# A change to a kernel

A Trainium2 kernel in raw Bass. Each change is traced through the code before it is run; then its result is given, and at the end why.

## The inputs

From the reference program:

~~~python
kernel_name = 'mk_flamingo_gated_d2_seqx_r8_3856e9'
~~~

The reference program's inputs, by name, type and shape:

~~~text
x: float32 [4, 256, 256]
ctx_512: float32 [4, 256, 64]
mask_SxS2_bk1: bool [256, 256]
mask_BxS2_bf0: bool [4, 256]
g_xattn: float32 [2]
g_ffn: float32 [2]
L0_xattn_Wq: float32 [64, 64]
L0_xattn_bq: float32 [64]
L0_xattn_Wk: float32 [64, 64]
L0_xattn_bk: float32 [64]
L0_ffn_router_w: float32 [8, 256]
L0_ffn_shared_gate: float32 [176, 256]
L0_ffn_shared_up: float32 [176, 256]
L0_ffn_shared_down: float32 [256, 176]
L0_ffn_w_gate: float32 [8, 176, 256]
L0_ffn_w_up: float32 [8, 176, 256]
L0_ffn_w_down: float32 [8, 256, 176]
L1_xattn_Wq: float32 [2048, 256]
L1_xattn_w_kc_q: float32 [16, 128, 192]
L1_xattn_w_kc_kv: float32 [16, 128, 64]
L1_xattn_W_qr: float32 [16, 192, 64]
L1_xattn_W_kr: float32 [16, 64, 64]
L1_xattn_Wo: float32 [256, 2048]
L1_ffn_Wr: float32 [256, 8]
L1_ffn_Wg: float32 [8, 256, 256]
L1_ffn_Wu: float32 [8, 256, 256]
L1_ffn_Wd: float32 [8, 256, 256]
~~~

## The kernel

This version passes the check below. Parts that the changes do not touch are left out, as marked.

~~~python
from contextlib import ExitStack
import numpy as np
import concourse.bass as bass
from concourse import mybir
ALU = mybir.AluOpType
ACT = mybir.ActivationFunctionType
F32 = mybir.dt.float32
F32R = mybir.dt.float32r
BF16 = mybir.dt.bfloat16
U8 = mybir.dt.uint8
U32 = mybir.dt.uint32
I32 = mybir.dt.int32
AX = mybir.AxisListType
P = 128
B, S, H = 4, 256, 256
T = S // P
HC = H // P
DC = 64
NE = 8
I0 = 176
NH = 16
NP = NH // 2
# ... lines 23 to 31 left out
SORTED = NE + MORE
# ... lines 33 to 35 left out
IP = 192
GU0 = 2 * HC * IP
WE0 = GU0 + 2 * H
J0 = NE + NE // 2
def take(stage, n=1):
    while n != 0:
        if next(stage, "over") == "over":
            assert n is None
            return
        n = n and n - 1
def spread(a, n, b, m):
    for _, s in sorted([((i + 0.5) / n, 0) for i in range(n)] + [((i + 0.5) / m, 1) for i in range(m)]):
        take((a, b)[s])
def run_all(attn0, fold, keys, share, dense0, plan0, tiles0, queries, body, output, ffn1_head, weights, plan, tiles):
    scores, fo, ks, d0, t0, w = attn0(), fold(), keys(), dense0(), tiles0(), weights()
    sh = [share(b) for b in range(B)]
    q, v, o = [queries(b) for b in range(B)], [body(b) for b in range(B)], [output(b) for b in range(B)]
    heads = [ffn1_head(b) for b in range(B)]
    take(scores, 2)
# ... lines 55 to 63 stand in the diff
    take(fo)
    take(scores)
    take(sh[0])
    take(sh[3])
    take(fo)
    take(sh[0])
    take(d0)
    take(sh[0])
    for b in range(1, B):
        take(sh[b])
        take(d0)
        take(fo)
        take(sh[b])
        take(d0)
        take(sh[b])
        take(fo)
        take(d0)
        take(sh[b])
        take(d0)
        take(sh[b], None)
# ... lines 84 to 112 stand in the diff
            spread(v[b], 2, o[b - 1], 3)
            take(v[b])
            take(o[b - 1], None)
            spread(v[b], 3, q[b + 1], 2)
# ... lines 117 to 127 stand in the diff
    take(v[3])
# ... lines 129 to 154 stand in the diff
    take(t, None)
def flamingo(nc, d, out):
    ctx = ExitStack()
    with ctx:
# ... lines 159 to 163 left out
        ident_b = sb("ident_b", [P, P], BF16)
# ... lines 165 to 173 left out
        SG = 2 * I0 + NE
        wr1 = sb("wr1", [P, HC, NE])
        with nc.sbuf_tensor("early_go", [P, 2 * NP * H], F32) as early:
            early_go = early[:, :]
        Go = sb("Go", [P, 2, NP, H], F32R)
# ... lines 179 to 256 left out
        w_kr = folding("w_kr", [P, NP, DC])
# ... lines 258 to 263 left out
        NXIN = 4
        xin = sb("xin", [P, NXIN, H])
# ... lines 266 to 270 left out
        ctxs = passing("ctxs", [P, 2, NP, S], F32R)
        f2s = passing("f2s", [P, 2, HC * S], F32R)
        Qs_odd = passing("Qs_odd", [P, 2, NP, S], F32R)
        Mq = passing("Mq", [P, 2, HC, NH * DC], F32R)
        with nc.sbuf_tensor("over32", [P, 2 * NP * S], F32) as over_q:
            over32 = over_q[:, :]
        Qs = [passing("Qs_even", [P, 2, NP, S], F32R), Qs_odd]
        ex = over32[:, 0:1024].rearrange("p (n t s) -> p n t s", n=2, t=T)
        egh = over32[:, 1024:4096].bitcast(BF16)
        eg, he = (egh[:, n * J0 * S:(n + 1) * J0 * S].rearrange("p (j s) -> p j s", j=J0) for n in range(2))
# ... lines 281 to 285 left out
        th = passing("th", [P, T, I0])
        hs = passing("hs", [P, T, I0])
# ... lines 288 to 292 left out
        gu_all = passing("gu_all", [P, J0 * 2 * S], BF16)
        gu = gu_all[:, :].rearrange("p (j a s) -> p j a s", j=J0, a=2)
        early = gu_all[:, :].bitcast(F32)
        cxT = early[0:DC, 0:1024]
        qkT = early[0:DC, 1024:2048].rearrange("p (n a s) -> p n a s", n=2, a=2)
        mask_u8 = early[:, 2048:2048 + 384].bitcast(U8)
        mask_s = mask_u8[:, 0:512].rearrange("p (t s) -> p t s", t=T)
        mask_k = mask_u8[:, 512:1536].rearrange("p (b s) -> p b s", b=B)
# ... lines 301 to 311 stand in the diff
        gv = sb("gv", [P, 2, H])
        hh = sb("hh", [P, 2, H])
        hTs = sb("hTs", [P, 2, 2, IC * P], F32R)
# ... lines 315 to 326 left out
        bank = [ctx.enter_context(nc.psum_tensor(f"bank{i}", [P, 512], F32)) for i in range(8)]
        def rows(bk):
            return bk[:].rearrange("p (t h) -> p t h", t=T)
# ... lines 330 to 335 left out
        ld_xin = [sem(f"ld_xin_{n}") for n in range(NXIN)]
# ... lines 337 to 342 left out
        S_ = {}
        for n in ("pool_step mask_f mask_sum rstd_ready zero_set dve_step "
                  "rope_step kT_ready k_hi k_split stats_done f0_ready f2_ready f3_ready qk_sb qk_ready s0_ready "
                  "s0_masked max0 exp0 x1_ready x2_ready x3_ready w1_hi w1_lo "
                  "fT0_ready fT2_ready fT3_ready fT0_sb f2_hi f2_lo fT3_sb fTb_ready su_ready gu_ready gu_sb eg_exp eg_ready e1 he_ready "
                  "router_sb router_exp th_ready hs_ready hsT_ready hsT_sb sd_ready xs_ready "
                  "d_ready de_sb cde_ready w_used y_sum e_fold eb_sb f_fold f_sb mt_fold mt_sb m_fold m_hi m_lo g_fold g_hi g_lo act_const "
                  "chosen0_ready rank0_ready slots0_ready table0_ready xT0_ready xT0_sb gu0_ready gu0_sb eg0_exp he0_ready "
                  "hT0_ready hT0_sb eg0_ready e0_inv pad_set d0_ready y0_sb acc0_ready "
                  "q_ready q_hi q_split s_ready m_ready mT_ready mT_sb sT_ready p_ready pv_ready ctx_ready "
                  "cT_ready cT_hi cT_lo o_ready r1_ready chosen_ready rank_ready slots_ready table_ready "
# ... lines 354 to 356 left out
        def done(ins, name, k=1):
            cnt[name] = cnt.get(name, 0) + k
            ins.then_inc(S_[name], k)
        def own(eng, name):
            eng.wait_ge(S_[name], cnt[name])
# ... lines 362 to 370 left out
        def wait_fill0(pe, i):
            if i - 2 >= J0:
                pe.wait_ge(S_["de_sb"], i - 2 - J0 + 1)
# ... lines 374 to 394 left out
                    pe.wait_ge(S_["mT_sb"], pb + 1)
            return bank1(b, i)
        def bank_st(n):
# ... lines 398 to 406 stand in the diff
        def wait_fill_t(pe, kind, i):
            n = FILL_AT[kind, i] - 4
            if n >= 0:
                k, j = FILLS_T[n]
                if k == "x":
                    pe.wait_ge(S_["xT0_sb"], j + 1)
                elif k == "g":
                    pe.wait_ge(S_["gu0_sb"], j + 1)
# ... lines 415 to 418 left out
            return bank_t(kind, i)
        def bank_v(pr):
            return bank[(7, 4)[pr % 2]]
# ... lines 422 to 429 left out
        def m_of(part, pr):
            return Mq[:, part, :, pr * P:(pr + 1) * P]
# ... lines 432 to 462 left out
        def _(sp):
# ... lines 464 to 500 left out
            def load_x0(i):
                if i == 0:
                    sp.wait_ge(S_["e_fold"], NP)
                    sp.wait_ge(scattered, PLACED)
                if i >= NXIN:
                    sp.wait_ge(S_["xT0_ready"], i - NXIN + 1)
                sp.dma_start(xin[:, i % NXIN], xs0[i * P:(i + 1) * P, :]).then_inc(ld_xin[i % NXIN], 16)
            def store_y0(i):
                sp.wait_ge(S_["y0_sb"], i + 1)
                sp.dma_start(ys0[i * P:(i + 1) * P, :], y0[:, i % 2]).then_inc(y_out[i % 2], 16)
            for i in range(NXIN):
                load_x0(i)
            for s in range(SORTED + 3):
                if s >= 3:
                    store_y0(s - 3)
                if s + NXIN < SORTED:
                    load_x0(s + NXIN)
            def load_w1(k):
                e, m = divmod(k, 3)
                if k >= NWIN:
                    sp.wait_ge(S_["w1_lo"], k - NWIN + 1)
                sp.dma_start(w_in[:, k % NWIN].rearrange("p (c i) -> p c i", c=IC),
                             d[("L1_ffn_Wg", "L1_ffn_Wu", "L1_ffn_Wd")[m]][e].rearrange("(c p) i -> p c i", p=P)).then_inc(ld_w1[k % NWIN], 16)
            def load_x(i):
                n = SORTED + i
                if i == 0:
                    sp.wait_ge(scattered, 2 * PLACED)
                if i >= NXIN:
                    sp.wait_ge(S_["xT_ready"], i - NXIN + 1)
                sp.dma_start(xin[:, n % NXIN], xs[i * P:(i + 1) * P, :]).then_inc(ld_xin[n % NXIN], 16)
            def store_y(i):
# ... lines 532 to 547 stand in the diff
                if s + 6 < SORTED:
                    load_x(s + 6)
            ov = out.rearrange("b (t p) h -> p b t h", p=P)
            for t in range(T):
# ... lines 552 to 556 left out
        def _(pool):
# ... lines 558 to 564 left out
            done(pool.tensor_scalar(mask_sf[:], mask_s, MASKED, None, ALU.mult), "mask_f")
            done(pool.tensor_scalar(mask_kf, mask_k, MASKED, None, ALU.mult), "mask_f")
# ... lines 567 to 596 left out
                    for k in range(2):
                        pool.indirect_dma_start(xs0, bass.IndirectOffsetOnAxis(slot0[:, (b - 1) * T + t, k:k + 1], 0),
                                                sort_rows[:, b - 1, t], None).then_inc(scattered, 16)
# ... lines 600 to 608 stand in the diff
                        pool.wait_ge(y_out[par], 16 * ((SORTED + 1 - par) // 2))
                for t in range(T):
                    for k in range(2):
# ... lines 612 to 616 left out
            def scatter():
                pool.wait_ge(S_["slots_ready"], 1)
                pool.wait_ge(zeroed, 32)
                for n in range(NS * T):
                    for k in range(2):
                        pool.indirect_dma_start(xs, bass.IndirectOffsetOnAxis(slot[:, n, k:k + 1], 0),
                                                f3_of(n // T)[:, n % T], None).then_inc(scattered, 16)
# ... lines 624 to 641 left out
            def rotate():
                loaded(pool, "cx")
                h2 = DC // 2
                def tab(w, lo, n):
                    return w[:, None, :, lo:lo + n].to_broadcast([P, B, T, n])
                cv, rv, kvv = (w.rearrange("p (b t) c -> p b t c", b=B) for w in (cx, rot, kv[:]))
                done(pool.memset(kv[:, :, DC:DC + 1], 1.0), "rope_step")
                done(pool.tensor_tensor(rv[:, :, :, 0:h2], cv[:, :, :, h2:DC], tab(sin, 0, h2), ALU.mult), "rope_step")
                done(pool.tensor_tensor(rv[:, :, :, h2:DC], cv[:, :, :, 0:h2], tab(sin, h2, h2), ALU.mult), "rope_step")
                done(pool.tensor_tensor(kvv[:, :, :, 0:DC], cv, tab(cos, 0, DC), ALU.mult), "rope_step")
# ... lines 652 to 671 left out
            rstd_of(0)
            w1_split(0)
            rstd_of(1)
# ... lines 675 to 683 stand in the diff
            gather()
        @block.scalar
        def _(act):
            def attn0():
# ... lines 688 to 690 left out
                done(act.activation(ident_b[:], ident[:], ACT.Copy), "act_const")
                done(act.activation(ident_r[:], ident[:], ACT.Copy), "act_const")
                for n in range(2):
                    done(act.activation(negmT[:, n].rearrange("p (h k) -> p h k", h=2), ident[:, 0:2, None].to_broadcast([P, 2, P]), ACT.Copy),
                         "act_const")
                for b in range(B):
# ... lines 697 to 699 left out
                    for t in range(T):
                        done(act.activation(ex[:, b % 2, t], sc[b % 2][:, t], ACT.Exp, bias=small[:, b % 2, 0, t:t + 1],
# ... lines 702 to 704 left out
            def share(b):
# ... lines 706 to 710 left out
                done(act.activation(flat(fT[:]), bank[0][:], ACT.Copy), "fT0_sb")
                yield
                for t in range(T):
# ... lines 714 to 716 left out
                    done(act.activation(th[:, t], bank[(3, 0)[t]][:, 0:I0], ACT.Tanh, scale=0.5), "th_ready")
                yield
                act.wait_ge(S_["router_sb"], b + 1)
                done(act.activation(el[:], lgm[:], ACT.Exp), "router_exp")
# ... lines 721 to 726 left out
                done(act.activation(hsT[:, 0], bank[0][:, 0:S], ACT.Copy, scale=0.5), "hsT_sb")
# ... lines 728 to 730 left out
            def dense0():
# ... lines 732 to 744 left out
                for n in range(8):
# ... lines 746 to 748 left out
                    done(act.activation(flat(de[:, n % 2]), bank0(J0 + n)[:], ACT.Copy), "de_sb")
# ... lines 750 to 753 left out
            def keys():
                yield
                for n in range(2):
                    act.wait_ge(S_["kT_ready"], n + 1)
                    for lo in (0, DC):
                        done(act.activation(Kh[lo:lo + DC, n * 512:(n + 1) * 512], bank_k(n)[0:DC, :], ACT.Copy), "k_hi")
                    yield
            def fold():
                for s in range(NP + 3):
                    if s < NP:
# ... lines 764 to 766 left out
                        act.activation(ea_s[s % 2], bank[4][:], ACT.Copy)
                        done(act.activation(eb_s[s % 2], bank[5][:, 0:H], ACT.Copy), "eb_sb")
                    if 1 <= s < NP + 1:
# ... lines 770 to 772 left out
                        done(act.activation(f_s[:, (s - 1) % 2], bank[6][:, 0:H], ACT.Copy), "f_sb")
                    if 2 <= s < NP + 2:
# ... lines 775 to 777 left out
                        done(act.activation(mt_s[:, (s - 2) % 2], bank[7][:, 0:H], ACT.Copy), "mt_sb")
                    if s >= 3:
                        act.wait_ge(S_["m_fold"], s - 2)
                        done(act.activation(m_of(0, s - 3), fold_out(), ACT.Copy), "m_hi")
                    yield
                for n in range(4):
# ... lines 784 to 787 left out
                    done(act.activation(flat(Go[:, 0, 2 * n:2 * n + 2]), bank_go(n)[:], ACT.Copy), "g_hi")
                    yield
            def plan0():
# ... lines 791 to 815 stand in the diff
                        done(act.activation(flat(heT0[:, i % 2]), bank_t("h", i)[:, 0:2 * P], ACT.Copy), "hT0_sb")
                    yield
                for _ in range(NS):
                    yield
            def queries(b):
# ... lines 821 to 824 left out
                done(act.activation(f2s[:, 0], bank1(b, 0)[:], ACT.Copy), "f2_hi")
                yield
                for n in range(4):
# ... lines 828 to 830 left out
                    for par in range(2):
                        half = slice(DC * par, DC * par + DC)
                        done(act.activation(flat(Qs[b % 2][half, par, 2 * n:2 * n + 2]), bank1(b, FILL_Q + n)[half, :], ACT.Copy), "q_hi")
                    yield
                for _ in range(NP):
# ... lines 836 to 839 left out
                done(act.activation(negmT[0:NH, b % 2], bank1(b, FILL_MT)[0:NH, 0:S], ACT.Copy), "mT_sb")
                yield
            def body(b):
                if b == 0:
                    act.wait_ge(S_["f_fold"], NP)
                for h in range(NH + 4):
                    if h < NH:
# ... lines 847 to 850 left out
                        done(act.activation(flat(pT[:, n % 3]), bank_st(n)[:], ACT.Exp), "p_ready")
                    if h >= 7 and (h - 7) % 4 == 0:
# ... lines 853 to 856 left out
                        done(act.activation(flat(ctxs[:, 0, 2 * k:2 * k + 2]), bank[0][:], ACT.Copy), "cT_hi")
# ... lines 858 to 919 left out
        PARTS = ((0, 0), (0, 1), (1, 0))
        @block.tensor
        def _(pe):
# ... lines 923 to 989 left out
            def dense0():
                pe.wait_ge(S_["fTb_ready"], 1)
                loaded(pe, "w0_gu")
                for j in range(J0):
                    bk = wait_fill0(pe, j)
# ... lines 995 to 1021 left out
                pe.wait_ge(S_["he_ready"], J0)
                for n in range(8):
                    t, q = n // 4, n % 4
                    bk = wait_fill0(pe, J0 + n)
# ... lines 1026 to 1037 left out
            def keys():
                yield
                pe.wait_ge(S_["rope_step"], 5)
                pe.wait_ge(S_["eb_sb"], NP)
# ... lines 1042 to 1047 left out
            def fold():
# ... lines 1049 to 1081 left out
                def turn(p):
                    pe.wait_ge(S_["mt_sb"], p + 1)
                    pe.wait_ge(S_["eb_sb"], min(p + 4, NP))
# ... lines 1085 to 1100 left out
                for n in range(4):
                    if n == 0:
                        pe.wait_ge(S_["f_sb"], NP)
                    elif n == 1:
                        pe.wait_ge(S_["mt_sb"], NP)
                    elif n == 2:
                        pe.wait_ge(S_["m_lo"], NP)
# ... lines 1108 to 1116 left out
            def places(bk, chosen_of):
                ts = [(b, t) for b in range(NS) for t in range(T)]
                for n, (b, t) in enumerate(ts):
                    pe.matmul(bk[:, 128:128 + NE], perm_c[:, 1], chosen_of[:, b, t], start=(n == 0), stop=(n == len(ts) - 1))
                for n, (b, t) in enumerate(ts):
                    o = bk[:, 64 + n * NE:64 + (n + 1) * NE]
                    for k, (b1, t1) in enumerate(ts[:n]):
# ... lines 1124 to 1132 left out
            def tiles0():
# ... lines 1134 to 1138 left out
                def turn_x(i):
                    pe.wait_ge(ld_xin[i % NXIN], 16 * (i // NXIN + 1))
                    bk = wait_fill_t(pe, "x", i)
                    for c in range(HC):
                        ins = pe.transpose(bk[:, c * P:(c + 1) * P], xin[:, i % NXIN, c * P:(c + 1) * P], ident[:])
                    done(ins, "xT0_ready")
                def gate_up(i):
                    pe.wait_ge(S_["xT0_sb"], i + 1)
                    bk = wait_fill_t(pe, "g", i)
                    for c in range(HC):
                        ins = pe.matmul(bk[:, 0:2 * IP], xT0[:, i % 2, c], weights_of(i, c * 2 * IP, 2 * IP), start=(c == 0), stop=(c == 1))
                    done(ins, "gu0_ready")
# ... lines 1151 to 1159 stand in the diff
                    bk = wait_fill_t(pe, "d", i)
                    for c in range(2):
# ... lines 1162 to 1189 stand in the diff
                else:
# ... lines 1191 to 1206 stand in the diff
                if b == 0:
                    pe.wait_ge(S_["m_lo"], NP)
                transpose_f(wait_fill1(pe, b, 0), f[:, 1], "fT2_ready")
                yield
                pe.wait_ge(S_["f2_lo"], b + 1)
                for n in range(4):
                    bk = wait_fill1(pe, b, FILL_Q + n)
                    for j in range(2):
                        pr = 2 * n + j
                        steps = [(c, pm, pf) for c in range(HC) for pm, pf in PARTS]
                        for k, (c, pm, pf) in enumerate(steps):
                            ins = pe.matmul(bk[:, j * S:(j + 1) * S], Mq[:, pm, c, pr * P:(pr + 1) * P],
# ... lines 1219 to 1223 left out
                for h in range(NH):
                    par, pr = h % 2, h // 2
                    bk = wait_fill1(pe, b, FILL_S + h)
                    pe.wait_ge(S_["q_split"], 8 * b + 2 * (pr // 2 + 1))
                    for t in range(T):
                        ins = pe.matmul(bk[:, t * S:(t + 1) * S], Qs[b % 2][:, par, pr, t * P:(t + 1) * P], Kh[:, b * S:(b + 1) * S],
# ... lines 1230 to 1233 left out
                bk = wait_fill1(pe, b, FILL_MT)
                pe.wait_ge(S_["m_ready"], NH * (b + 1))
                for t in range(T):
                    ins = pe.transpose(bk[0:NH, t * P:(t + 1) * P], negm[:, t], ident[:])
                done(ins, "mT_ready")
                yield
            def body(b):
                def scores_T(h):
                    par, pr = h % 2, h // 2
# ... lines 1243 to 1255 left out
                def values(h):
# ... lines 1257 to 1259 left out
                    if h % 2 == 0 and m >= 2:
                        pe.wait_ge(S_["ctx_ready"], m - 1)
# ... lines 1262 to 1267 left out
                def turn_ctx(k):
                    pe.wait_ge(S_["ctx_ready"], NP * b + 2 * k + 2)
                    if 4 * b + k:
                        pe.wait_ge(S_["cT_lo"], 4 * b + k)
                    else:
                        pe.wait_ge(S_["y0_sb"], SORTED)
                    for j in range(2):
                        for t in range(T):
                            pr = 2 * k + j
# ... lines 1277 to 1288 left out
            def ffn1_head(b):
                bk = bank_head(b)
                yield
                pe.wait_ge(S_["f3_ready"], 2 * (b + 1))
                if b == NS:
                    pe.wait_ge(S_["ctx_ready"], NP * B)
# ... lines 1295 to 1316 left out
            def tiles():
                more = []
                def turn_x(i):
                    n = SORTED + i
                    pe.wait_ge(ld_xin[n % NXIN], 16 * (n // NXIN + 1))
                    if i == 0:
                        pe.wait_ge(S_["cT_lo"], 4 * B)
# ... lines 1324 to 1357 left out
                def turn_h(i):
                    pe.wait_ge(S_["h1_ready"], i + 1)
                    if i < 2:
                        pe.wait_ge(S_["x3_ready"], B)
                    else:
                        pe.wait_ge(S_["hT1_lo"], i - 1)
                    for c in range(IC):
                        ins = pe.transpose(bank_h(i)[:, c * P:(c + 1) * P], hh[:, i % 2, c * P:(c + 1) * P], ident[:])
                    done(ins, "hT1_ready")
                def down(i):
                    pe.wait_ge(S_["hT1_lo"], i + 1)
                    if i >= 2:
                        pe.wait_ge(S_["y_sb"], min(i - 1, SORTED))
                    if i >= SORTED + 2:
                        pe.wait_ge(S_["sum_ready"], i - 1 - SORTED)
                    ps = [(c, ph, pw) for c in range(IC) for ph, pw in PARTS]
                    for k, (c, ph, pw) in enumerate(ps):
                        ins = pe.matmul(bank_d(i)[:, 0:H], hTs[:, i % 2, ph, c * P:(c + 1) * P],
                                        weights_of(i, 2048 + (2 * pw + c) * H, H), start=(k == 0), stop=(k == len(ps) - 1))
                    done(ins, "d1_ready")
# ... lines 1378 to 1393 left out
        def _(dve):
# ... lines 1395 to 1545 left out
            def share(b):
# ... lines 1547 to 1553 left out
                for t in range(T):
# ... lines 1555 to 1557 left out
                    done(dve.scalar_tensor_tensor(hs[:, t], th[:, t], 1.0, bank[(3, 0)[t]][:, I0:2 * I0], ALU.add, ALU.mult), "hs_ready")
                router([bank[(3, 0)[t]][:, 2 * I0:SG] for t in range(T)], b)
# ... lines 1560 to 1566 left out
                done(dve.scalar_tensor_tensor(x[:, b], f[:, 0], tgate[:, 2:3], x[:, b], ALU.mult, ALU.add), "xs_ready")
                yield
            def dense0():
                def weigh_up(j):
                    done(dve.tensor_tensor(he[:, j], eg[:, j], gu[:, j, 1, :], ALU.mult), "he_ready")
                for j in range(J0 + 1):
# ... lines 1573 to 1579 left out
                    if j < J0:
                        yield
                own(dve, "e1")
                weigh_up(J0 - 1)
                yield
                for n in range(8):
# ... lines 1586 to 1589 left out
                    for a in range(2):
                        done(dve.tensor_scalar(cde[:, n % 2, a], de[:, n % 2, a], comb[:, t, 2 * q + a:2 * q + a + 1], None, ALU.mult),
# ... lines 1592 to 1595 left out
                dve.wait_ge(S_["w_used"], 8)
                own(dve, "xs_ready")
                done(dve.scalar_tensor_tensor(x[:, 0], rows(bank[3]), tgate[:, 2:3], x[:, 0], ALU.mult, ALU.add), "x2_ready")
                own(dve, "x2_ready")
# ... lines 1600 to 1605 stand in the diff
                def x_of(i):
                    dve.wait_ge(S_["xT0_ready"], i + 1)
# ... lines 1608 to 1624 stand in the diff
                    yield
                for b in range(1, B):
                    for t in range(T):
                        for k in range(2):
                            n = ((b - 1) * T + t) * 2 + k
                            dve.wait_ge(ld_ga[n % NGA], 16 * (n // NGA + 1))
                            done(dve.tensor_scalar(ga0[:, n % NGA], ga0[:, n % NGA], wk0_f[:, b - 1, t, k:k + 1], None, ALU.mult), "dve_step")
                    own(dve, "dve_step")
                    for k in range(2):
                        for t in range(T):
                            n = ((b - 1) * T + t) * 2 + k
                            done(dve.scalar_tensor_tensor(x[:, b, t], ga0[:, n % NGA], tgate[:, 2:3], x[:, b, t], ALU.mult, ALU.add), "acc0_ready")
# ... lines 1637 to 1639 left out
            def keys():
                yield
                for n in range(2):
                    dve.wait_ge(S_["k_hi"], 2 * n + 2)
                    for lo in (0, DC):
                        done(dve.tensor_tensor(Kl[lo:lo + DC, n * 512:(n + 1) * 512], bank_k(n)[0:DC, :],
                                               Kh[0:DC, n * 512:(n + 1) * 512].bitcast(F32), ALU.subtract), "k_split")
                    yield
            def fold():
                for s in range(NP + 3):
# ... lines 1650 to 1653 left out
                for n in range(4):
                    dve.wait_ge(S_["g_hi"], n + 1)
                    done(dve.tensor_tensor(flat(Go[:, 1, 2 * n:2 * n + 2]), bank_go(n)[:], flat(Go[:, 0, 2 * n:2 * n + 2]).bitcast(F32),
                                           ALU.subtract), "g_lo")
                    yield
            def output(b):
# ... lines 1660 to 1662 left out
                done(dve.scalar_tensor_tensor(x[:, b], rows(bank[3]), tgate[:, 1:2], x[:, b], ALU.mult, ALU.add), "x3_ready")
# ... lines 1664 to 1666 left out
            def queries(b):
# ... lines 1668 to 1674 left out
                for n in range(4):
                    pb = bank1(b, FILL_Q + n)
                    dve.wait_ge(S_["q_hi"], 8 * b + 2 * n + 2)
                    for par in range(2):
                        hi = slice(DC * par, DC * par + DC)
                        lo = slice(DC * (1 - par), DC * (1 - par) + DC)
# ... lines 1681 to 1691 left out
            def body(b):
# ... lines 1693 to 1696 left out
                for h in range(NH + 4):
                    if h >= 3 and h % 2 and h <= NH + 1:
                        pr = (h - 3) // 2
# ... lines 1700 to 1841 left out
def experts0(w_gate, w_up, w_down):
    out = np.zeros((P, NE, WE0), np.float32)
    for c in range(HC):
        for a, w in enumerate((w_gate, w_up)):
            lo = (2 * c + a) * IP
# ... lines 1847 to 1886 left out
~~~

## The check

Each version is built for the chip and then run in the instruction-level simulator with its race detector on. The run must end, and the outputs must be finite and agree with the reference within bounds. A version can fail by a data race, a semaphore race, a deadlock, NaN or inf, wrong values, a read of memory that it has not written, or a refusal by the build. The simulator fills memory that was never written with NaN and refuses most reads of bytes that still belong to an earlier tile.

## Change 1, to the kernel above

~~~diff
--- before.py
+++ after.py
@@ -55,9 +55,9 @@
     take(fo)
     take(sh[0])
     take(scores)
+    take(fo)
     take(sh[0])
     take(sh[1])
-    take(fo)
     take(scores)
     take(sh[0])
     take(sh[2])
@@ -84,29 +84,31 @@
     take(plan0(), None)
     take(fo)
     take(d0)
-    spread(d0, NE, fo, 4)
+    spread(d0, NE, fo, 2)
     take(d0, None)
     take(fo, None)
+    take(q[0], 2)
     take(ks, None)
-    take(q[0], 6)
+    take(q[0], 4)
     take(t0)
     spread(q[0], 8, t0, 10)
     take(q[0], None)
-    spread(t0, SORTED - 7, v[0], 6)
-    take(v[0], 5)
+    spread(t0, SORTED - 6, v[0], 4)
+    take(v[0], 4)
     take(t0)
-    take(v[0], 2)
+    take(v[0])
     take(q[1])
     take(v[0])
     take(q[1])
+    take(v[0])
+    spread(v[0], 4, q[1], 4)
     take(t0)
     spread(v[0], 4, q[1], 4)
-    take(t0)
     take(v[0], None)
-    spread(q[1], 8, o[0], 4)
-    take(q[1], None)
+    spread(q[1], 4, o[0], 3)
     take(t0, None)
     take(o[0], None)
+    take(q[1], None)
     for b in (1, 2):
         take(v[b])
         if b > 1:
@@ -117,11 +119,12 @@
         else:
             spread(v[b], 6, q[b + 1], 2)
         take(heads[b - 1])
-        spread(v[b], 5, q[b + 1], 5)
+        spread(v[b], 2, q[b + 1], 3)
         take(heads[b - 1])
-        spread(v[b], 4, q[b + 1], 5)
+        spread(v[b], 3, q[b + 1], 4)
         take(heads[b - 1], None)
-        spread(v[b], 3, q[b + 1], 3)
+        spread(v[b], 4, q[b + 1], 4)
+        spread(v[b], 3, q[b + 1], 2)
         take(v[b], None)
         take(q[b + 1], None)
         take(w, 1 + b // 2)
@@ -129,26 +132,33 @@
     spread(v[3], 2, o[2], 3)
     take(v[3])
     take(o[2], None)
+    take(w)
     take(v[3])
     take(heads[2])
     take(v[3], 2)
     take(heads[2])
+    take(w)
     take(v[3], 2)
     take(heads[2], None)
     take(v[3])
     take(plan(), None)
-    take(v[3], 3)
     take(w)
+    take(v[3], 4)
+    take(o[3])
+    take(v[3], 2)
+    take(o[3])
+    take(v[3], 2)
+    take(o[3])
     take(v[3], None)
-    take(w, 2)
     take(o[3], None)
     t = tiles()
+    take(t, 3)
+    take(w)
     take(t)
     take(w)
-    take(t)
+    take(t, 2)
     take(heads[3])
     take(t)
-    take(w)
     take(heads[3])
     take(t)
     take(heads[3], None)
@@ -301,11 +311,11 @@
         NGA = 8
         ga0 = gu_all[:, 0:NGA * H].rearrange("p (n h) -> p n h", n=NGA)
         xT0 = gu_all[:, 2048:2560].rearrange("p (n c s) -> p n c s", n=2, c=HC)
-        gu0 = gu_all[:, 2560:3328].rearrange("p (n a i) -> p n a i", n=2, a=2)
-        eg0 = gu_all[:, 3328:3712].rearrange("p (n i) -> p n i", n=2)
-        he0 = gu_all[:, 3712:4224].rearrange("p (n i) -> p n i", n=2)
-        heT0 = gu_all[:, 4224:4736].rearrange("p (n c s) -> p n c s", n=2, c=2)
-        y0 = gu_all[:, 4736:5248].rearrange("p (n h) -> p n h", n=2)
+        gu0 = gu_all[:, 2560:3712].rearrange("p (n a i) -> p n a i", n=3, a=2)
+        eg0 = gu_all[:, 3712:4288].rearrange("p (n i) -> p n i", n=3)
+        he0 = gu_all[:, 4288:5056].rearrange("p (n i) -> p n i", n=3)
+        heT0 = gu_all[:, 5056:5568].rearrange("p (n c s) -> p n c s", n=2, c=2)
+        y0 = gu_all[:, 5568:6080].rearrange("p (n h) -> p n h", n=2)
         layer1.close()
         f3s = sb("f3s", [P, 2, HC * S], F32R)
         gt = sb("gt", [P, 2, H])
@@ -398,9 +408,9 @@
             return bank[1 + n % 2]
         TILE_BANKS = (5, 6, 3, 0)
         FILLS_T = [("x", 0), ("x", 1)]
-        for s_ in range(SORTED + 3):
-            FILLS_T += [("g", s_)] * (s_ < SORTED) + [("d", s_ - 2)] * (2 <= s_ < SORTED + 2)
-            FILLS_T += [("x", s_ + 2)] * (s_ + 2 < SORTED) + [("h", s_ - 1)] * (1 <= s_ < SORTED + 1)
+        for s_ in range(SORTED + 4):
+            FILLS_T += [("g", s_)] * (s_ < SORTED) + [("d", s_ - 3)] * (3 <= s_ < SORTED + 3)
+            FILLS_T += [("x", s_ + 2)] * (s_ + 2 < SORTED) + [("h", s_ - 2)] * (2 <= s_ < SORTED + 2)
         FILL_AT = {k: n for n, k in enumerate(FILLS_T)}
         def bank_t(kind, i):
             return bank[TILE_BANKS[FILL_AT[kind, i] % 4]]
@@ -532,16 +542,12 @@
                 n = SORTED + i
                 sp.wait_ge(S_["y_sb"], i + 1)
                 sp.dma_start(ys[i * P:(i + 1) * P, :], y[:, n % 2]).then_inc(y_out[n % 2], 16)
-            for k in range(13):
+            for k in range(22):
                 load_w1(k)
-            for i in range(NXIN):
+            for i in range(6):
                 load_x(i)
-            for k in range(13, 18):
+            for k in range(22, 3 * NE):
                 load_w1(k)
-            for k in range(18, 3 * NE):
-                load_w1(k)
-                if k in (19, 22):
-                    load_x(NXIN + (k - 19) // 3)
             for s in range(SORTED + 3):
                 if s >= 3:
                     store_y(s - 3)
@@ -600,9 +606,9 @@
             def weigh_up0():
                 for s in range(SORTED):
                     pool.wait_ge(S_["e0_inv"], s + 1)
-                    if s >= 2:
-                        pool.wait_ge(S_["hT0_ready"], s - 1)
-                    done(pool.tensor_tensor(he0[:, s % 2, 0:I0], eg0[:, s % 2, 0:I0], gu0[:, s % 2, 1, 0:I0], ALU.mult), "he0_ready")
+                    if s >= 3:
+                        pool.wait_ge(S_["hT0_ready"], s - 2)
+                    done(pool.tensor_tensor(he0[:, s % 3, 0:I0], eg0[:, s % 3, 0:I0], gu0[:, s % 3, 1, 0:I0], ALU.mult), "he0_ready")
             def gather0(b):
                 if b == 1:
                     for par in range(2):
@@ -675,9 +681,9 @@
             for e in range(1, 3):
                 w1_split(e)
             rstd_of(2)
-            scatter()
             for e in range(3, 6):
                 w1_split(e)
+            scatter()
             rstd_of(3)
             for e in range(6, NE):
                 w1_split(e)
@@ -791,25 +797,25 @@
                 yield
             def tiles0():
                 yield
-                for s in range(SORTED + 3):
+                for s in range(SORTED + 4):
                     if s < SORTED:
                         act.wait_ge(S_["gu0_ready"], s + 1)
-                        if s >= 2:
-                            act.wait_ge(S_["he0_ready"], s - 1)
-                        done(act.activation(gu0[:, s % 2], bank_t("g", s)[:, 0:2 * IP].rearrange("p (a i) -> p a i", a=2), ACT.Copy), "gu0_sb")
-                    if 2 <= s < SORTED + 2:
-                        i = s - 2
+                        if s >= 3:
+                            act.wait_ge(S_["he0_ready"], s - 2)
+                        done(act.activation(gu0[:, s % 3], bank_t("g", s)[:, 0:2 * IP].rearrange("p (a i) -> p a i", a=2), ACT.Copy), "gu0_sb")
+                    if 3 <= s < SORTED + 3:
+                        i = s - 3
                         act.wait_ge(S_["d0_ready"], i + 1)
                         if i >= 2:
                             act.wait_ge(y_out[i % 2], 16 * (i // 2))
                         done(act.activation(y0[:, i % 2], bank_t("d", i)[:, 0:H], ACT.Copy), "y0_sb")
                     if s < SORTED:
                         own(act, "gu0_sb")
-                        done(act.activation(eg0[:, s % 2, 0:I0], gu0[:, s % 2, 0, 0:I0], ACT.Exp, scale=-1.0), "eg0_exp")
+                        done(act.activation(eg0[:, s % 3, 0:I0], gu0[:, s % 3, 0, 0:I0], ACT.Exp, scale=-1.0), "eg0_exp")
                         own(act, "eg0_exp")
-                        done(act.activation(eg0[:, s % 2, 0:I0], eg0[:, s % 2, 0:I0], ACT.Copy, bias=1.0), "eg0_ready")
-                    if 1 <= s < SORTED + 1:
-                        i = s - 1
+                        done(act.activation(eg0[:, s % 3, 0:I0], eg0[:, s % 3, 0:I0], ACT.Copy, bias=1.0), "eg0_ready")
+                    if 2 <= s < SORTED + 2:
+                        i = s - 2
                         act.wait_ge(S_["hT0_ready"], i + 1)
                         if i >= 2:
                             act.wait_ge(S_["d0_ready"], i - 1)
@@ -1151,9 +1157,9 @@
                 def turn_h(i):
                     pe.wait_ge(S_["he0_ready"], i + 1)
                     bk = wait_fill_t(pe, "h", i)
-                    pe.matmul(bk[:, 0:P], he0[:, i % 2, 0:P], ident_b[:], start=True, stop=True)
+                    pe.matmul(bk[:, 0:P], he0[:, i % 3, 0:P], ident_b[:], start=True, stop=True)
                     for lo in (0, DC):
-                        ins = pe.matmul(bk[lo:lo + DC, P:2 * P], he0[:, i % 2, P:IP], ident_b[:], start=True, stop=True)
+                        ins = pe.matmul(bk[lo:lo + DC, P:2 * P], he0[:, i % 3, P:IP], ident_b[:], start=True, stop=True)
                     done(ins, "hT0_ready")
                 def down(i):
                     pe.wait_ge(S_["hT0_sb"], i + 1)
@@ -1162,28 +1168,26 @@
                         ins = pe.matmul(bk[:, 0:H], heT0[:, i % 2, c], weights_of(i, GU0 + c * H, H), start=(c == 0), stop=(c == 1))
                     done(ins, "d0_ready")
                 more.extend(read_table(w_at0, "table0_ready", WE0))
-                pe.wait_ge(S_["pad_set"], 2)
+                pe.wait_ge(S_["pad_set"], 3)
                 pe.wait_ge(S_["g_lo"], 4)
                 pe.wait_ge(S_["k_split"], 4)
                 pe.wait_ge(S_["x2_ready"], 1)
                 turn_x(0)
                 turn_x(1)
                 yield
-                for s in range(SORTED + 3):
+                for s in range(SORTED + 4):
                     if s < SORTED:
                         gate_up(s)
-                    if 2 <= s < SORTED + 2:
-                        down(s - 2)
+                    if 3 <= s < SORTED + 3:
+                        down(s - 3)
                     if s + 2 < SORTED:
                         turn_x(s + 2)
-                    if 1 <= s < SORTED + 1:
-                        turn_h(s - 1)
+                    if 2 <= s < SORTED + 2:
+                        turn_h(s - 2)
                     yield
                 for _ in range(NS):
                     yield
             def output(b):
-                pe.wait_ge(S_["cT_lo"], 4 * (b + 1))
-                pe.wait_ge(S_["ctx_ready"], NP * (b + 1))
                 pe.wait_ge(S_["g_lo"], 4)
                 if b:
                     pe.wait_ge(S_["router_sb"], B + b)
@@ -1191,16 +1195,17 @@
                     pe.wait_ge(S_["y0_sb"], SORTED)
                 if b == B - 1:
                     pe.wait_ge(S_["table_ready"], 1)
-                for n in range(3):
-                    for t, pr in OUTPUT[6 * n:6 * n + 6]:
-                        for k, (pc, pg) in enumerate(PARTS):
-                            ins = pe.matmul(bank[3][:, t * H:(t + 1) * H], ctxs[:, pc, pr, t * P:(t + 1) * P], Go[:, pg, pr],
-                                            start=(pr == 0 and k == 0), stop=(pr == NP - 1 and k == 2))
-                    if n == 2:
+                for n in range(4):
+                    pe.wait_ge(S_["cT_lo"], 4 * b + n + 1)
+                    for pr in (2 * n, 2 * n + 1):
+                        for t in range(T):
+                            for k, (pc, pg) in enumerate(PARTS):
+                                ins = pe.matmul(bank[3][:, t * H:(t + 1) * H], ctxs[:, pc, pr, t * P:(t + 1) * P], Go[:, pg, pr],
+                                                start=(pr == 0 and t == 0 and k == 0), stop=(pr == NP - 1 and t == 1 and k == 2),
+                                                skip_group_check=True)
+                    if n == 3:
                         done(ins, "o_ready")
                     yield
-                yield
-            OUTPUT = [(t, pr) for t in range(T) for pr in range(NP)]
             def queries(b):
                 yield
                 pe.wait_ge(S_["f2_ready"], 2 * (b + 1))
@@ -1600,6 +1605,9 @@
                 later_norm(0)
                 yield
             def plan0():
+                own(dve, "he_ready")
+                for n in range(3):
+                    done(dve.memset(he0[:, n, I0:IP], 0.0), "pad_set")
                 count_places(bank[0], "rank0_ready", onehot0, slot0, "slots0_ready", w_at0, "table0_ready", float(WE0), 0.0)
                 yield
             def tiles0():
@@ -1608,17 +1616,14 @@
                     if i >= 2:
                         dve.wait_ge(S_["gu0_ready"], i - 1)
                     done(dve.tensor_copy(flat(xT0[:, i % 2]), bank_t("x", i)[:, 0:HC * P]), "xT0_sb")
-                dve.wait_ge(S_["he_ready"], J0)
-                for n in range(2):
-                    done(dve.memset(he0[:, n, I0:IP], 0.0), "pad_set")
                 x_of(0)
                 x_of(1)
                 yield
-                for s in range(SORTED + 3):
+                for s in range(SORTED + 4):
                     if s + 2 < SORTED:
                         x_of(s + 2)
                     if s < SORTED:
-                        e = eg0[:, s % 2, 0:I0]
+                        e = eg0[:, s % 3, 0:I0]
                         dve.wait_ge(S_["eg0_ready"], s + 1)
                         with nc.allow_low_precision(reason="the reference rounds each step of this sigmoid to bfloat16"):
                             done(dve.reciprocal(e, e), "e0_inv")
~~~

### Trace

1. Hunks, in order.
 - `run_all`: `fo`, `q[0]`, `t0`, `v`, `q`, `o`, `w`, `heads`, `t` takes reordered.
 - `gu_all` views: `gu0`, `eg0`, `he0` become three slots, `heT0` and `y0` move.
 - `FILLS_T`: `h` lags two steps, `d` lags three; banks 5, 6, 3, 0.
 - SP: `load_w1` 0..21, then `load_x` 0..5, then `load_w1` 22, 23.
 - Pool: `weigh_up0` modulo 3; `scatter()` after splits 3..5.
 - ACT and PE `tiles0`: modulo 3, lags, `pad_set` 3.
 - PE `output`: per-pair `cT_lo` waits, one accumulation start for bank 3.
 - DVE: pad memsets move to `plan0`; `tiles0` has one more step.

2. Views. `gu0` 2560+3·384=3712; `eg0` 3712+3·192=4288; `he0` 4288+3·256=5056; `heT0` to 5568; `y0` to 6080. `gu_all` holds 12·2·256=6144 columns. No overlap, and `ga0` and `xT0` stay below 2560.

3. Does the moved memset hit live `gu`? Pads are columns 4464:4480, 4720:4736, 4976:4992, which lie in `gu` slots j=8 and 9. `own(dve, "he_ready")` waits only for the count issued so far, so the takes of `d0` before `plan0` matter. There is one after `sh[0]` and four for each b in 1..3, thus 13. DVE `dense0` yields after j=0..11 (12 takes); take 13 runs j=12, then `weigh_up(J0 - 1)`, then yields. So all twelve `weigh_up` calls are issued, and the wait is for 12. Every `gu` reader feeding them has finished. The removed `dve.wait_ge(S_["he_ready"], J0)` is replaced on the same queue ahead of `x_of(0)`, and PE's `pad_set` 3 carries it on to the other engines.

4. Slot reuse. ACT writes `gu0[s%3]` after `he0_ready` s-2, meaning Pool's product s-3 finished; that also covers `eg0`. Pool writes `he0[s%3]` after `hT0_ready` s-2, meaning `turn_h(s-3)` has read it. At s=3 both wait for 1. `heT0` keeps two slots, and copy i waits for `d0_ready` i-1. These match modulo 3 and modulo 2.

5. Fills. First ones: x0, x1, g0, x2, g1, x3, g2, x4, h0, g3, d0, x5, h1. PE issues g, d, x, h per step, the same order. h0 (8) follows g1 (4), `gu0_sb` 2; d0 (10) follows g2 (6), `gu0_sb` 3, an early operation of ACT step 2. In the middle, each fill follows the previous one of its kind. At the end, with S=`SORTED`: h(S-4) follows x(S-1), g(S-1) follows h(S-5), h(S-3) follows d(S-5), h(S-2) follows g(S-1), d(S-1) follows d(S-3). Every evacuation sits in an earlier ACT or DVE step.

6. Can the longer pipeline deadlock? PE step s: `down(s-3)` needs h(s-3), copied in ACT step s-1; `turn_h(s-2)` needs Pool s-2, fed from ACT and DVE step s-2. ACT step s waits for d(s-3), issued after g(s) with nothing from ACT step s needed. SP iteration s stores y0(s-3) before loading x0(s+4); PE needs x0(s+4) only in step s+2. The loop closes forward.

7. `turn_ctx(0)` and `output(0)` wait for `y0_sb` `SORTED` on PE's own earlier work. The last `down` is step S+2, take S+4. Takes of `t0`: 1+10+(S-6)=S+5, during which `v[0]` gets at most four. ACT's first context copy is h=7, so `turn_ctx(0)` should not be that early (PE's line is left out). The next `take(t0)` is DVE's b=1 accumulation, before the first `take(q[1])`, so that accumulation is issued before DVE reaches the second batch's queries. The second extra take covers b=2, and `take(t0, None)` covers b=3. That agrees with the added step.

8. `output`. Is accumulation sound with both halves interleaved in bank 3? The start flag is on pr=0, t=0, k=0 only. The Trainium skill's PSUM page says it clears the bits of the whole bank on the quadrants written, so the t=1 half's first matmul overwrites, and later ones add. The halves use disjoint columns, the idiom that page permits. The missing stop on t=0 has no effect on chip. `skip_group_check=True` names a group check.

9. Removed waits: `cT_lo` 4b+n+1 covers pairs 2n and 2n+1, read in step n. ACT's `cT_hi` precedes it if DVE's subtraction waits for it; that line is left out. At the end `cT_lo` is 4b+4, the old value. `o_ready` comes on the fourth take; DVE's lines before `x3_ready` are left out, and exactly three takes precede the final one in every interleaving.

10. `o[3]` inside `v[3]`: before `o[3]` take 1, `v[3]` has had 14 takes, and pair-group 0 is copied at h=7; before take 2, 16, with h=11; before take 3, 18, with h=15. The last group falls in `take(v[3], None)`, before `take(o[3], None)`. Bank 3 is not among the body's printed banks 0, 1, 2, 7, 4. `router_sb` 7 and `table_ready` precede it, through `heads[2]` and `plan`.

11. Weights against scatter. Splits 0..5 come before `scatter()`; `load_w1(21)` needs `w1_lo` 22-NWIN. If a split yields three counts, 18 come from six, so NWIN≥4; the old 13 loads with nine counts needed the same. Takes of `w`: three by the loop's end, the sixth right after `plan`, before any tile. `load_x(4)` and `load_x(5)` need `xT_ready` 1 and 2, while `w` take 8 (windows 21..23) follows four tile takes. Window 22 needs split 6, after `rstd_of(3)`, whose x3 is issued in `take(o[3], None)`. No cycle appears. PE's per-tile weight wait is left out.

12. `q[0]` two takes before `keys`. PE waits for `f2_ready` 2 and `m_lo` 8, both issued earlier: `f2_ready` in DVE's first take of `q[0]`, `m_lo` since `fo` is exhausted. Could `bank1(0, 0)` coincide with `bank_k`, or `f2s` with what `keys` reads? `keys` waits for `eb_sb`, the evacuation of banks 4 and 5, which suggests those banks; the definitions of `bank_k`, `bank1` and the allocations are left out. This remains open.

13. The early `fo` move keeps 4+6+1=11 takes, NP+3, before the four Go steps. Two in the spread and two in `None` complete them.

14. Weighing. No printed fault survives. The riskiest new access is the pad memset over `gu` slots 8 and 9, closed by `own(dve, "he_ready")` after 13 takes. What remains is the unseen bank and buffer map for the early `q[0]` transposes, a possible race. The forecast is a pass.

Verdict before the run: it passes the check (chance of passing: 75 in 100).

### Result

The version passed the check. It also gave the right result on a Trainium2 chip.

## Why change 1 passed

A near version deadlocked:

~~~text
DeadlockException: Deadlock detected!
simulate(): machine quiescent with 15 timeline(s) still parked — deadlock:
  Core 0: ACT waits for PE, PE waits for ACT.
  Core 0: ACT is stuck at I-1188 (Activation, kernel.py:854): cT_ready (Sem231) is 0 and must be >= 1. PE I-3021 (Matmult, kernel.py:1274) would add 1, but comes 3 instructions after I-3018, where PE is stuck; 15 more instructions would add to it.
  Core 0: PE is stuck at I-3018 (Matmult, kernel.py:1274): y0_sb (Sem218) is 13 and must be >= 19. ACT I-1194 (Activation, kernel.py:802) would add 1, but comes 4 instructions after I-1188, where ACT is stuck; 5 more instructions would add to it.
[cut]
~~~

From that version to this one (the hunks that bear on the fault; 16 others are left out):

~~~diff
--- before.py
+++ after.py
@@ -85,24 +85,29 @@
     take(fo)
     take(d0)
-    spread(d0, NE, fo, 4)
+    spread(d0, NE, fo, 2)
     take(d0, None)
     take(fo, None)
+    take(q[0], 2)
     take(ks, None)
+    take(q[0], 4)
+    take(t0)
+    spread(q[0], 8, t0, 10)
     take(q[0], None)
+    spread(t0, SORTED - 6, v[0], 4)
+    take(v[0], 4)
     take(t0)
-    spread(t0, SORTED + 3, v[0], 11)
-    take(t0)
-    take(v[0], 2)
+    take(v[0])
     take(q[1])
     take(v[0])
     take(q[1])
+    take(v[0])
+    spread(v[0], 4, q[1], 4)
     take(t0)
     spread(v[0], 4, q[1], 4)
-    take(t0)
     take(v[0], None)
-    spread(q[1], 8, o[0], 4)
-    take(q[1], None)
+    spread(q[1], 4, o[0], 3)
     take(t0, None)
     take(o[0], None)
+    take(q[1], None)
     for b in (1, 2):
         take(v[b])
~~~

The place most easily broken is the first context transpose. `turn_ctx(0)` makes PE wait for `y0_sb` to reach `SORTED`, and ACT's `cT_hi` copy at h=7 waits for that transpose. All 19 `y0` copies must therefore stand ahead of that copy in ACT's program.

The near version used `spread(t0, SORTED + 3, v[0], 11)` after one `take(t0)`. The eighth `v[0]` take (h=7) fell at 7.5/11, after 1+15 takes of `t0`. ACT's tile steps then reached s=14, whose copy, at the two-step lag of the kernel before change 1, is i=12, so 13 copies. The message shows the same: PE I-3018 needs `y0_sb` 19 and has 13; ACT I-1188 waits for `cT_ready`, while I-1194, a missing increment, stands behind it.

This version takes 1+10 and then `spread(t0, SORTED - 6, v[0], 4)`: 24 takes of `t0` beside four of `v[0]`. The last `y0` copy is at s=21, take 23. `take(v[0], 4)` reaches h=7 only afterwards.

The deciding rule is program order on one engine: the message shows it, and the Trainium skill gives ScalarE's queue as strict FIFO. The wait itself stands in both versions.

The trace in hindsight. The forecast was right. Step 7 decided it: S+5 takes of `t0`, the last `down` at take S+4, and `v[0]` at "at most four", which is 24, 23 and 4. Step 14 named the pad memset as the riskiest access, although the near run broke at the wait of step 7.

Steps 7, 9, 11 and 12 rested partly on left-out lines: PE's call of `turn_ctx`, DVE's `cT_lo` subtraction, the per-tile weight wait, and the maps of `bank_k` and `bank1`. The passing run settles the doubt of step 12 for the simulator. The chip run adds a right result, not proof that no race exists.

To carry over. When takes of interleaved stages are moved, count on each in-order engine whether every increment that a cross-engine wait needs is issued before that engine's own wait on the blocked partner, here 19 `y0` copies before the h=7 copy.
